# A change to a kernel

A Trainium2 kernel in raw Bass. Each change is traced through the code before it is run; then its result is given, and at the end why.

## The inputs

From the reference program:

~~~python
kernel_name = 'mk_flamingo_gated_d2_seqx_r8_5d1c3a'
~~~

The reference program's inputs, by name, type and shape:

~~~text
x: float32 [64, 64, 256]
ctx_2048: float32 [64, 64, 256]
g_xattn: float32 [2]
g_ffn: float32 [2]
L0_xattn_Wq: float32 [256, 256]
L0_xattn_bq: float32 [256]
L0_xattn_Wk: float32 [256, 256]
L0_xattn_bk: float32 [256]
L0_xattn_Wv: float32 [256, 256]
L0_xattn_bv: float32 [256]
L0_xattn_Wo: float32 [256, 256]
L0_xattn_bo: float32 [256]
L0_ffn_gate_w: float32 [16, 256]
L0_ffn_gate_b: float32 [16]
L0_ffn_w1: float32 [16, 176, 256]
L0_ffn_b1: float32 [16, 176]
L0_ffn_w2: float32 [16, 256, 176]
L0_ffn_b2: float32 [16, 256]
L0_ffn_w3: float32 [16, 176, 256]
L0_ffn_b3: float32 [16, 176]
L0_ffn_ws1: float32 [352, 256]
L0_ffn_bs1: float32 [352]
L0_ffn_ws2: float32 [256, 352]
L0_ffn_bs2: float32 [256]
L0_ffn_ws3: float32 [352, 256]
L0_ffn_bs3: float32 [352]
L1_xattn_w: float32 [256]
L1_xattn_u: float32 [256]
L1_ffn_gate_weight: float32 [64, 256]
L1_ffn_gate_up_weights: float32 [64, 256, 192]
L1_ffn_down_weights: float32 [64, 96, 256]
~~~

## The kernel

This version passes the check below. Parts that the changes do not touch are left out, as marked.

~~~python
from contextlib import ExitStack
import concourse.bass as bass
from concourse import mybir
F32 = mybir.dt.float32
BF16 = mybir.dt.bfloat16
I32 = mybir.dt.int32
U32 = mybir.dt.uint32
ALU = mybir.AluOpType
ACT = mybir.ActivationFunctionType
AX = mybir.AxisListType.X
P = 128
D = 256
KC = D // P
NTOK = 64 * 64
NT = NTOK // P
GT = 4
GS = GT * P
NG = NTOK // GS
HEADS = 16
HD = D // HEADS
TB = P // HD
NN = GS // TB
BR = P // HEADS
BC = NN // BR
SEQ = 64
GB = GS // SEQ
EPS = 1e-5
LOW = -1e38
HS = 352
HSP = [128, 128, 96]
CHOICES = 8
TD = 16
YB = 8
HB = 4
NB = TD // HB
WB = 8
CH1 = CHOICES + 1
META = CHOICES + 2 * CH1
RW = D + META
RS = NB
SUM_ROOM = 8
SUM_ROOM0 = 10
YR = {"a": 13, "b": YB}
IX = 32
FAR = 4096
ROUND = 12582912.0
VT = YB
VE = 2 * VT
class Layer:
    def __init__(self, name, experts, top, hidden, chunks, bias):
        self.name, self.E, self.K, self.H, self.NC, self.bias = name, experts, top, hidden, chunks, bias
        self.MH = hidden // chunks
        self.tiles = -(-(NTOK * top // P + experts - 1) // TD) * TD
        self.up0 = 2 * KC * hidden
        self.W = self.up0 + chunks * D
        self.bits = (experts - 1).bit_length()
L0 = Layer("a", 16, 6, 176, 2, True)
L1 = Layer("b", 64, 8, 96, 1, False)
MT = max(L0.tiles, L1.tiles)
UNITS = KC * NG
GROUP_STEPS = 24
STAGGER = 3
MIX0 = 70
KEYS0 = MIX0 - 6
ROWS0 = MIX0 + 19
# ... lines 66 to 71 stand in the diff
    qkv_d = nc.dram_tensor("qkv_d", (NG, 3, D, GS), F32).ap()
    o_d = nc.dram_tensor("o_d", (NG, D, GS), F32).ap()
    x_d = nc.dram_tensor("x_d", (P, NT * D), F32).ap()
    xs_d = {L.name: nc.dram_tensor(f"xs_{L.name}", (L.tiles * P, RW), F32).ap() for L in (L0, L1)}
    void_d = nc.dram_tensor("void_d", (VE * P, RW), F32).ap()
    y_d = {L.name: nc.dram_tensor(f"y_{L.name}", (NTOK * CHOICES + VE * P, D), F32).ap() for L in (L0, L1)}
    ctx = ExitStack()
    with ctx:
        names = {}
        def sb_in(stack):
            def sb(name, shape, dt=F32):
                names[name] = names.get(name, 0) + 1
                return stack.enter_context(nc.sbuf_tensor(f"{name}_{names[name]}", shape, dt))
            return sb
        def sem(name):
            return ctx.enter_context(nc.semaphore(name))
        sb = sb_in(ctx)
        big = NT * D * 4
        x_res = nc.alloc_sbuf_tensor_at("x_res", [P, NT, D], F32, offset=nc.sbuf_top - big)
        q_room = 3 * HEADS * NN * 4
        q_first = nc.alloc_sbuf_tensor_at("q_pad0", [P, 3 * HEADS, NN], F32, offset=nc.sbuf_top - big - q_room)
        ident = sb("ident", [P, P])
        ones = sb("ones", [P, P])
        ones_h = sb("ones_h", [P, P], BF16)
        before = sb("before", [P, P], BF16)
        tgate = sb("tgate", [P, 4])
        stats = sb("stats", [P, NT, 6])
        mean = sb("mean", [P, NT])
        rstd = sb("rstd", [P, NT])
        mean_v = sb("mean_v", [P, NT])
        tmp_t = sb("tmp_t", [P, NT])
        slot_of = sb("slot_of", [P, NT, CHOICES], I32)
        tile_no = sb("tile_no", [P, MT + HB])
        lane = sb("lane", [P, 1])
        tail = sb("tail", [P, NT, CH1 + 1])
        tile_w = sb("tile_w", [1, MT // 4], I32)
        need_w = sb("need_w", [1, MT // HB], I32)
        first_open = sb("first_open", [P, NG])
        place = {L.name: sb(f"place_{L.name}", [1, 4]) for L in (L0, L1)}
        tile_ef = sb("tile_ef", [P, MT])
        h_y = sb("h_y", [P, YB, D])
        e_xT = h_y[:].rearrange("p (s c a) d -> p s c (a d)", s=2, c=KC)
        ps = ctx.enter_context(nc.psum_tensor("ps", [P, 8, 512], F32))
        with ExitStack() as st:
            s_ = sb_in(st)
            k_diag = [s_(f"k_diag{s}", [P, TB, HEADS, NN]) for s in range(2)]
            k_end = nc.sbuf_base
            v_diag = s_("v_diag", [P, TB, HD, NN])
            bo_row = s_("bo_row", [P, D])
            a_base = nc.sbuf_base
            q_pad = [q_first, s_("q_pad1", [P, 3 * HEADS, NN])]
            probs = s_("probs", [P, 2, BC * P])
            pT_pad = s_("pT_pad", [P, NN, 3 * HEADS])
            o_nm = s_("o_nm", [P, BC * P])
            oT = s_("oT", [P, 2, HEADS, NN])
            smax = s_("smax", [P, BC * TB])
            rsum = s_("rsum", [P, 2, BC * TB])
            assert nc.sbuf_base <= nc.sbuf_top - big - q_room
        with ExitStack() as st:
            s_ = sb_in(st)
            s_("diagonals", [P, (a_base - nc.sbuf_base) // 4])
            n_x = s_("n_x", [P, 2, GT, D])
            a_w = s_("a_w", [P, 3 * KC, D])
            a_b = s_("a_b", [P, 3 * KC])
            a_ctx = s_("a_ctx", [P, 2, KC, GS])
            a_xT = s_("a_xT", [P, 2, KC, GS])
            a_kv = s_("a_kv", [P, 2, 2 * KC, GS])
            a_q = s_("a_q", [P, KC, GS])
            assert nc.sbuf_base <= nc.sbuf_top - big - q_room, (nc.sbuf_base, nc.sbuf_top - big - q_room)
        def routing(s_, E, late=None):
            s_late = late or s_
            r = dict(
                p=s_("r_p", [P, GT, E]), hot=s_("r_hot", [P, GT, E]),
                ge=s_("r_ge", [P, GT, E]), s=s_("r_s", [P, GT, E]), m=s_("r_m", [P, GT, E], BF16),
                t1=s_("r_t1", [P, GT]), t2=s_("r_t2", [P, GT]), val=s_("r_val", [P, GT, CHOICES]),
                idx=s_("r_idx", [P, GT, CHOICES], U32), sl=s_("r_sl", [P, GT, CHOICES]), ie=s_("r_ie", [P, E]),
                cnt=[s_(f"r_cnt{i}", [P, E]) for i in range(2)], K=[s_(f"r_K{i}", [P, E]) for i in range(2)],
                end=[s_(f"r_end{i}", [P, E]) for i in range(2)], off=s_("r_off", [P, E]), base=s_("r_base", [P, E]),
                lim=s_("r_lim", [P, E]), up=s_("r_up", [P, E]), new=s_("r_new", [P, E]), d=s_("r_d", [P, E]),
                dg=s_("r_dg", [P, E]), on=s_("r_on", [P, E]), endc=s_("r_endc", [P, NG]),
                acc=s_late("r_acc", [P, MT]), acc_h=s_late("r_acc_h", [P, MT], BF16), fl=s_late("r_fl", [P, MT]),
                word=s_late("r_word", [1, MT // 4]))
            return r
        with ExitStack() as st:
            s_ = sb_in(st)
            s_("h_x", [P, NB, HB, RW])
            r_l = {"a": routing(s_, L0.E)}
            r_by = s_("r_by", [P, GT, L0.E])
            hot4 = s_("hot4", [P, GT, L0.K, L0.E])
            hot4p = s_("hot4p", [P, GT, L0.K, L0.E])
            r_gb = s_("r_gb", [P, L0.E])
            e_g0 = s_("e_g0", [P, KC, L0.E])
            e_w1 = s_("e_w1", [P, KC, HS])
            e_w3 = s_("e_w3", [P, KC, HS])
            e_w2 = s_("e_w2", [P, 3, D])
            e_b = s_("e_b", [P, 6])
            e_bs2 = s_("e_bs2", [P, D])
            e_z = s_("e_z", [P, 2, 2 * D])
            e_sg = s_("e_sg", [P, 2, GS])
            e_h = s_("e_h", [P, 3, GS])
            d_base = nc.sbuf_base
            d_w = s_("d_w", [P, KC, D])
            d_o = s_("d_o", [P, 2, KC, GS])
            g0_end = nc.sbuf_base
# ... lines 176 to 182 stand in the diff
            with ExitStack() as st1:
                s1 = sb_in(st1)
                h_l = {"b": small(s1, L1)}
                h_xT = s1("h_xT", [P, 2, KC, P])
                h_h = s1("h_h", [P, 2, L1.H])
                h_hT = s1("h_hT", [P, 2, L1.NC, P])
                s_b = s1("s_b", [P, CHOICES // 2 * D])
                s_x = s1("s_x", [P, 2, D])
                w1_base = nc.sbuf_top - L1.E * L1.W * 4 - 256
                assert nc.sbuf_base <= w1_base
                s1("gap1", [P, (w1_base - nc.sbuf_base) // 4])
                w_all1 = s1("w_all1", [P, L1.E * L1.W])
            with ExitStack() as st1:
                s1 = sb_in(st1)
                late_base = [None]
                with ExitStack() as st2:
                    s2 = sb_in(st2)
                    s2("r_room", [P, (8896 + 32) // 4])
                    late_base[0] = nc.sbuf_base
                    h_pair = s2("h_pair", [P, 2, 2 * D])
                    h_l["a"] = small(s2, L0)
                    h_h0 = s2("h_h0", [P, 2, L0.NC, L0.MH + 1])
                    h_y2 = s2("h_y2", [P, YR["a"] - YB, D])
                    k_base = nc.sbuf_base
                    h_c = s2("h_c", [P, 2, L0.K * D])
                    if nc.sbuf_base < d_base:
                        s2("gap2", [P, (d_base - nc.sbuf_base) // 4])
                    h_e = s2("h_e", [P, 2, HB, RW])
                    if nc.sbuf_base < g0_end:
                        s2("gap3", [P, (g0_end - nc.sbuf_base) // 4])
                    b_sel = s2("b_sel", [P, L0.E, P], BF16)
                    b_row = s2("b_row", [P, 2 * L0.H], BF16)
                    with ExitStack() as st3:
                        s3 = sb_in(st3)
                        b_f = s3("b_f", [P, 2, 2 * L0.H])
                        b_h = s3("b_h", [P, 2 * L0.H], BF16)
                    unit_base = nc.sbuf_base
                    w_k = [s2(f"w_k{c}", [P, GB, SEQ + 1]) for c in range(KC)]
                    w_o = [s2(f"w_o{c}", [P, GB, SEQ + 1]) for c in range(KC)]
                    w_a = [s2(f"w_a{c}", [P, GB, SEQ + 1]) for c in range(KC)]
                    w_e = [s2(f"w_e{c}", [P, GB, SEQ + 1]) for c in range(KC)]
                    w_q = [s2("w_q0", [P, GB, SEQ + 1])]
                    w0_base = nc.sbuf_top - big - L0.E * L0.W * 4
                    assert nc.sbuf_base <= w0_base, (nc.sbuf_base, w0_base)
                    if nc.sbuf_base < w0_base:
                        s2("gap4", [P, (w0_base - nc.sbuf_base) // 4])
                    w_all0 = s2("w_all0", [P, L0.E * L0.W])
                    assert nc.sbuf_base == nc.sbuf_top - big
                    xg = s2("xg", [P, XG, GT, D])
                    w_n1 = s2("w_n1", [P, GT, D])
                    w_q.append(s2("w_q1", [P, GB, SEQ + 1]))
                    w_dec = s2("w_dec", [P, KC, GB, SEQ + 1])
                    w_v = s2("w_v", [P, KC, GS])
                    w_xT = s2("w_xT", [P, KC, GS])
                    e_g1 = s2("e_g1", [P, KC, L1.E])
                    w_wu = s2("w_wu", [P, 2 * KC])
                    w_half = s2("w_half", [P, 2 * KC])
                    assert nc.sbuf_base <= nc.sbuf_top, (nc.sbuf_base, nc.sbuf_top)
                with ExitStack() as st2:
                    s2 = sb_in(st2)
                    def late(name, shape, dt=F32):
                        t = nc.alloc_sbuf_tensor_at(name, shape, dt, offset=late_base[0])
                        late_base[0] += -(-shape[1] * (2 if dt == BF16 else 4) // 32) * 32
                        return t
                    r0_base = late_base[0]
                    r_l["b"] = routing(s2, L1.E, late)
                    assert nc.sbuf_base <= r0_base, (nc.sbuf_base, r0_base)
# ... lines 250 to 253 left out
        with ExitStack() as st:
            s_ = sb_in(st)
            s_("h_x", [P, NB, HB, RW])
# ... lines 257 to 259 left out
        x_ring = {"a": [h_e[:, m] for m in range(2)] + [h_x[:, m] for m in range(SL1, NB)],
                  "b": [h_x[:, m] for m in range(NB - 1)]}
# ... lines 262 to 268 left out
        assert sum(void_parts) * VT == L1.tiles
# ... lines 270 to 333 left out
        for L in (L0, L1):
            n = L.name
            lay[n] = dict(
                row_st=row_st if L is L0 else row_st1, slots=NB if L is L0 else SL1,
# ... lines 338 to 343 left out
                s_done=sem(f"s_done{n}"),
                h_done=sem(f"h_done{n}"),
                ht_done=sem(f"ht_done{n}"),
                ht_ready=sem(f"ht_ready{n}") if L is L1 else None,
                d_done=sem(f"d_done{n}"),
                y_done=sem(f"y_done{n}"),
                y_st=y_st, y0=0 if L is L0 else 16 * (L0.tiles // YR["a"]),
            )
        sx_in = sem("sx_in")
        s_done = sem("s_done")
# ... lines 354 to 417 left out
        halves = [h_x[:, NB - 1].rearrange("p j c -> p (j c)")[:, 0:CHOICES // 2 * D], s_b[:]]
# ... lines 419 to 425 left out
        def voids_landed(eng, g):
            eng.wait_ge(void0_st[g % 2], 16 * sum(voids_of(i + 1) - voids_of(i) for i in range(2 + g % 2, g + 1, 2)))
        def voids1_landed(eng, g):
            eng.wait_ge(void1_st[g % 2], void10 + 16 * sum(void_parts[g % 2:g + 1:2]))
# ... lines 430 to 433 left out
        def wait_stage(eng, name):
            eng.wait_ge(stage_done, sum(ended_by[s] for s in stages[:stages.index(name) + 1]))
# ... lines 436 to 438 left out
        def result_buffer(L, i):
            first = len(y_first[L.name])
            return y_first[L.name][i] if i < first else y_ring[L.name][(i - first) % YR[L.name]]
# ... lines 442 to 448 left out
        def results_landed(eng, L, tiles=None):
# ... lines 450 to 456 left out
        def _(sp):
# ... lines 458 to 568 left out
            def token_in(t):
                if t % GT == 0:
                    results_landed(sp, L1, tiles_of_groups(L1, t // GT + 1))
                if t:
                    sp.wait_ge(s_done, t)
# ... lines 574 to 583 left out
            def slots(L):
# ... lines 585 to 589 left out
                if L is L1:
# ... lines 591 to 593 left out
                def dispatched_from(m):
                    if L is L0 and m < 2:
                        sp.wait_ge(op_done, NG)
                    elif L is L0:
                        sp.wait_ge(row_st[m], 16 * GT * L0.K * (NG // NB))
# ... lines 599 to 602 left out
                sp.wait_ge(need_ready, 1 if L is L0 else 2)
                for m in range(-(-(MIX_STEPS + 1) // HB) + nb - 1 if L is L0 else max(n, max(load_at) + 1)):
                    if m < n:
                        if m >= nb:
                            sp.wait_ge(q["t_done"], HB * (m - nb + 1) + (0 if L is L0 else 2))
# ... lines 608 to 613 left out
                    if L is L0:
# ... lines 615 to 620 left out
            def default_copy1(i):
                part = next(k for k in range(NG) if i < sum(void_parts[:k + 1]))
# ... lines 623 to 673 left out
            sp.wait_ge(s_done, NT - GT)
# ... lines 675 to 685 left out
        w_count = {"a": L0.E // 4, "b": L0.E // 4 + sum(-(-(e1 - e0) // WB) for e0, e1 in weight_parts)}
        @block.gpsimd
        def _(pool):
# ... lines 689 to 767 left out
            def store(L, i):
                pool.wait_ge(lay[L.name]["y_done"], i + 1 if L is L0 else i + YB + 1)
                pool.sem_inc(spacer, 1)
                pool.indirect_dma_start(
                    y_d[L.name], bass.IndirectOffsetOnAxis(ap=h_l[L.name]["ix"][:, i % IX:i % IX + 1], axis=0),
                    result_buffer(L, i), None).then_inc(result_stored(L, i), 16)
# ... lines 774 to 788 left out
        def _(pe):
# ... lines 790 to 889 left out
            def turned(L, g):
                pe.wait_ge(g_norm, done[L.name] + g + 1)
                for j in range(GT):
                    for c in range(KC):
                        m = pe.transpose(ps[:, turn_bank[L.name] + c, j * P:(j + 1) * P], h_x[:, g % NB, j, c * P:(c + 1) * P],
# ... lines 895 to 970 left out
            def experts(L, w_all):
                q = lay[L.name]
                h1 = L.H // L.NC
# ... lines 974 to 980 left out
                                         rows[:, s % HB, c * P:(c + 1) * P], ident[:])
                    m.then_inc(q["t_done"], 1)
                def up(i, s, e):
                    pe.wait_ge(q["t_ready"], i + 3)
                    for c in range(KC):
                        m = pe.matmul(ps[:, 2 + s % 2, 0:2 * L.H], h_xT[:, s % 2, c, :],
                                      w_all[:, bass.ds(e * L.W + c * 2 * L.H, 2 * L.H)],
                                      start=(c == 0), stop=(c == KC - 1))
                    m.then_inc(q["u_done"], 1)
                def turn(i, s):
                    pe.wait_ge(q["h_done"], i + 3)
                    for j in range(L.NC):
                        m = pe.transpose(ps[0:h1, 4 + s % 2, j * P:(j + 1) * P],
                                         h_h[:, s % 2, j * h1:(j + 1) * h1], ident[:])
                    m.then_inc(q["ht_done"], 1)
                def down(i, s, e):
                    pe.wait_ge(q["ht_ready"], i + 3)
                    pe.wait_ge(q["y_done"], i + YB - 1)
                    for j in range(L.NC):
                        w = h1 + (1 if L.bias and j == 0 else 0)
                        m = pe.matmul(ps[:, 6 + s % 2, 0:D], h_hT[0:w, s % 2, j, :],
                                      w_all[0:w, bass.ds(e * L.W + L.up0 + j * D, D)],
                                      start=(j == 0), stop=(j == L.NC - 1))
                    m.then_inc(q["d_done"], 1)
                last = [None] * 4
                def body(b, first):
                    known = list(last)
                    for s in range(TD):
                        j = TD * b + s
                        tr(j, s, b)
                        if not (first and s < 3):
                            turn(j - 3, (s - 3) % TD)
                        if not (first and s < 1):
                            up(j - 1, (s - 1) % TD, known[s + 3])
                        if s % 4 == 0:
                            known += four_experts(pe, L, TD // 4 * b + s // 4)
                        if not (first and s < 4):
                            down(j - 4, (s - 4) % TD, known[s])
                    last[:] = known[TD:]
                pe.wait_ge(w_in, 16 * w_count[L.name])
                body(0, True)
                for b in range(1, L.tiles // TD):
                    body(b, False)
                n = L.tiles
                known = last
                turn(n - 3, (n - 3) % TD)
                up(n - 1, (n - 1) % TD, known[3])
                down(n - 4, (n - 4) % TD, known[0])
                turn(n - 2, (n - 2) % TD)
                down(n - 3, (n - 3) % TD, known[1])
                turn(n - 1, (n - 1) % TD)
                down(n - 2, (n - 2) % TD, known[2])
                down(n - 1, (n - 1) % TD, known[3])
            def first_experts():
                q = lay["a"]
                h1 = L0.MH
                def tr(j):
                    nb = len(x_ring["a"])
                    if j % HB == 0:
                        pe.wait_ge(q["x_in"][j // HB % nb], 16 * (j // HB // nb) + 16)
                    for c in range(KC):
                        m = pe.transpose(ps[:, j % 2, c * P:(c + 1) * P],
                                         x_ring["a"][j // HB % nb][:, j % HB, c * P:(c + 1) * P], ident[:])
                    m.then_inc(q["t_done"], 1)
                def turn(i):
                    pe.wait_ge(q["h_done"], i + 1)
                    for k in range(L0.NC):
                        w = h1 + (1 if k == 0 else 0)
# ... lines 1049 to 1057 stand in the diff
                        m = pe.matmul(out_, h_pair[:, i % 2, c * P:(c + 1) * P],
                                      w_all0[:, bass.ds(e * L0.W + c * 2 * L0.H, 2 * L0.H)],
                                      start=False, stop=(c == KC - 1))
                    m.then_inc(q["u_done"], 1)
                def down(i, e):
                    if i >= 2:
# ... lines 1064 to 1070 stand in the diff
                pe.wait_ge(w_in, 16 * w_count["a"])
                known = []
                for j in range(MIX_STEPS):
                    if 2 <= j < L0.tiles + 6:
                        pe.wait_ge(q["t_ready"], j - 1)
                    if 0 <= j - 2 < L0.tiles:
                        up(j - 2, known[j - 2])
                    if 0 <= j - 6 < L0.tiles:
                        down(j - 6, known[j - 6])
                    if j < L0.tiles:
                        tr(j)
                    if 0 <= j - 4 < L0.tiles:
                        turn(j - 4)
                    if j < L0.tiles and j % 4 == 0:
                        known += four_experts(pe, L0, j // 4)
                    mixing(j)
            bank0, bank1 = MIX_BANKS
            def last_choices_summed():
                pe.wait_ge(k_in, 16)
                pe.wait_ge(lay["a"]["t_ready"], L0.tiles + 4)
                for h in range(2):
                    for k in range(L0.K):
                        m = pe.matmul(ps[:, h, :], ident[:], k_a[:, 2 * h:2 * h + 2, k * D:(k + 1) * D],
                                      start=(k == 0), stop=(k == L0.K - 1))
                m.then_inc(k_done, 1)
            def keys_turned(u):
                g, c = divmod(u, KC)
                pe.wait_ge(wk_xn, g + 1)
                if c == 1:
                    pe.wait_ge(wk_k, u)
                elif u:
                    pe.wait_ge(wk_yu, u)
                for j in range(GT):
                    m = pe.transpose(ps[:, bank0, j * P:(j + 1) * P], w_n1[:, j, c * P:(c + 1) * P], ident[:])
                m.then_inc(wk_tr, 1)
            def states_back(u):
                c = u % KC
                pe.wait_ge(wk_y, u + 1)
                if c == 0:
                    pe.wait_ge(wk_k, u + 2)
                else:
                    pe.wait_ge(wk_yu, u)
                for j in range(GT):
                    m = pe.transpose(ps[:, bank0, j * P:(j + 1) * P], w_y[c][:, j * P:(j + 1) * P], ident[:])
                m.then_inc(wk_yt, 1)
            def rows_turned(g, c):
                if c == 0:
                    pe.wait_ge(g_norm, NG + g + 1)
                    if g:
                        pe.wait_ge(wk_ranked, g)
                else:
                    pe.wait_ge(wk_xT, KC * g + 1)
                for j in range(GT):
                    m = pe.transpose(ps[:, bank1, j * P:(j + 1) * P],
                                     h_x[:, g % SL1, j, c * P:(c + 1) * P], ident[:])
                m.then_inc(g_tr, 1)
            def second_logits(g):
                pe.wait_ge(wk_xT, KC * (g + 1))
                for j in range(GT):
                    for c in range(KC):
                        m = pe.matmul(ps[:, bank1, j * L1.E:(j + 1) * L1.E], w_xT[:, c, j * P:(j + 1) * P],
                                      e_g1[:, c, :], start=(c == 0), stop=(c == KC - 1))
                m.then_inc(g_logit, 1)
            def mixing(j):
                if j == MIX0:
                    pe.wait_ge(wk_in, 48)
                for u, p in units_at(j):
# ... lines 1138 to 1159 left out
        def _(act):
# ... lines 1161 to 1247 left out
            def shared_gate(g, q):
# ... lines 1249 to 1252 left out
                act.activation(e_sg[0:w, n % 2, :], ps[0:w, 4 + 2 * (n % 2), :], ACT.Silu, bias=e_b[0:w, q:q + 1])\
# ... lines 1254 to 1260 left out
            def voids_in(g):
                if g >= 4:
                    voids_landed(act, g - 2)
                for i in range(voids_of(g), voids_of(g + 1)):
                    act.dma_start(default_rows[i], default_tiles[i % 2]).then_inc(void0_st[g % 2], 16)
            voids_in(2)
            deviations(L0, 1)
            turned(L0, 1)
            exponentials_of(L0, 1)
            voids_in(3)
            deviations(L0, 2)
            for g in range(NG):
                if g + 4 < NG:
                    voids_in(g + 4)
                for q in range(3):
                    shared_gate(g, q)
                if g + 2 < NG:
                    turned(L0, g + 2)
                if g + 3 < NG:
                    deviations(L0, g + 3)
                if g + 2 < NG:
                    exponentials_of(L0, g + 2)
            end_stage(act, "G0")
            def experts(L):
                q = lay[L.name]
                h1 = L.H // L.NC
                def tr(i, s):
                    act.wait_ge(q["t_done"], i + 3)
                    act.wait_ge(q["u_done"], i + 1)
                    act.copy(h_xT[:, s % 2].rearrange("p c n -> p (c n)"), ps[:, s % 2, 0:D])\
                       .then_inc(q["t_ready"], 1)
                def gate(i, s):
                    act.wait_ge(q["u_done"], i + 3)
                    act.wait_ge(q["h_done"], i + 1)
                    act.activation(h_l["b"]["sg"][:, s % 2, 0:L.H], ps[:, 2 + s % 2, 0:L.H], ACT.Silu).then_inc(q["s_done"], 1)
                def turn(i, s):
                    act.wait_ge(q["ht_done"], i + 3)
                    act.wait_ge(q["d_done"], i + 1)
                    act.copy(h_hT[0:h1, s % 2, 0:L.NC, :].rearrange("p j n -> p (j n)"),
                             ps[0:h1, 4 + s % 2, 0:L.NC * P]).then_inc(q["ht_ready"], 1)
                def body(b, first):
                    for s in range(TD):
                        j = TD * b + s
                        tr(j, s)
                        if not (first and s < 3):
                            turn(j - 3, (s - 3) % TD)
                        if not (first and s < 1):
                            gate(j - 1, (s - 1) % TD)
                act.preload_act_table(ACT.Silu)
                for b in range(L.tiles // TD):
                    body(b, b == 0)
                n = L.tiles
                turn(n - 3, (n - 3) % TD)
                gate(n - 1, (n - 1) % TD)
                turn(n - 2, (n - 2) % TD)
                turn(n - 1, (n - 1) % TD)
            def first_experts():
                q = lay["a"]
                def pair(j):
                    if j < L0.tiles:
                        act.wait_ge(q["t_done"], j + 1)
                    if j >= 2:
                        act.wait_ge(q["u_done"], min(j - 1, L0.tiles))
                    if j >= 4:
                        act.wait_ge(q["ht_done"], j - 3)
                    if j >= 6:
                        act.wait_ge(q["d_done"], j - 5)
# ... lines 1328 to 1341 stand in the diff
                        results_landed(act, L0, tiles_of_groups(L0, t // GT + 1))
                    if t >= 2:
                        act.wait_ge(t_done, t - 1)
                    act.dma_start(h_c[:, t % 2], y_tok[t // GT, :, t % GT, 0:L0.K * D]).then_inc(t_in[t % 2], 16)
                y_tok = y_d["a"][0:NTOK * CHOICES].rearrange("(g j p k) d -> g p j (k d)", j=GT, p=P, k=CHOICES)
                first_tokens = {}
                for g in range(NG - 1):
                    for i, step in enumerate((0, 0, 6, 9)):
                        first_tokens.setdefault(sums_from(g) + step, []).append(g * GT + i)
                act.preload_act_table(ACT.Silu)
                for j in range(MIX_STEPS):
                    if 0 <= j - 2 < L0.tiles:
                        gate(j - 2)
                    if 0 <= j - 6 < L0.tiles:
                        result(j - 6)
                    if j < L0.tiles + 4:
                        pair(j)
                    if j in first_tokens:
                        for t in first_tokens[j]:
                            token_in(t)
                    mixing(j)
            def part_of(g):
                return slice(g * GT, g * GT + GT)
            def scaled(g, dst, tiles):
                for j in tiles:
                    t = g * GT + j
                    m = act.activation(dst[:, j, 0:D], mixing_group(g)[:, j, :], ACT.Identity, bias=mean[:, t:t + 1],
                                       scale=rstd[:, t:t + 1])
                return m
            def key_deviations(g):
                act.wait_ge(wk_var, g + 1)
                act.activation(rstd[:, part_of(g)], mean_v[:, part_of(g)], ACT.Ln)
                act.drain()
                act.activation(rstd[:, part_of(g)], rstd[:, part_of(g)], ACT.Exp, scale=-0.5).then_inc(wk_std, 1)
            def row_deviations(g):
                act.wait_ge(g_var, NG + g + 1)
                act.activation(rstd[:, part_of(g)], mean_v[:, part_of(g)], ACT.Ln)
                act.drain()
                act.activation(rstd[:, part_of(g)], rstd[:, part_of(g)], ACT.Exp, scale=-0.5).then_inc(g_std, 1)
            def keys_normalised(g, half):
                act.wait_ge(wk_scale, g + 1)
                if g:
                    act.wait_ge(wk_tr, KC * g)
                m = scaled(g, w_n1, (2 * half, 2 * half + 1))
                if half:
                    m.then_inc(wk_xn, 1)
            def rows_normalised(g, half):
                act.wait_ge(g_scale, g + 1)
                m = scaled(g, h_x[:, g % SL1], (2 * half, 2 * half + 1))
                if half:
                    m.then_inc(g_norm, 1)
            def by_batch(bank):
                return ps[:, bank, :].rearrange("p (b t) -> p b t", t=SEQ)
            bank0, bank1 = MIX_BANKS
            def keys_out(u):
                act.wait_ge(wk_tr, u + 1)
                act.copy(w_k[u % KC][:, :, 1:SEQ + 1], by_batch(bank0)).then_inc(wk_k, 1)
            def decays(u):
                c = u % KC
                a, e = w_a[c][:, :, 1:SEQ + 1], w_e[c][:, :, 1:SEQ + 1]
                act.wait_ge(wk_t, u + 1)
                act.activation(a, a, ACT.Exp, bias=w_wu[:, c:c + 1]).then_inc(wk_exp, 1)
                act.activation(e, e, ACT.Exp).then_inc(wk_exp, 1)
            def logarithms(u):
                act.wait_ge(wk_q, u + 1)
                act.activation(w_q[u % KC][:], w_q[u % KC][:], ACT.Ln).then_inc(wk_ln, 1)
            def shares(u):
# ... lines 1409 to 1453 left out
        def _(dve):
            dve.sem_inc(sh_h, 2)
            dve.sem_inc(lay["b"]["y_done"], YB)
            dve.sem_inc(lay["b"]["h_done"], 2)
# ... lines 1458 to 1561 left out
            def normalised_rows(L, g):
                q = lay[L.name]
                part = slice(g * GT, g * GT + GT)
                if g >= NB:
                    dve.wait_ge(q["row_st"][g % NB], 16 * GT * L.K * (g // NB))
                dve.tensor_copy(h_x[:, g % NB, :, RW - CH1 - 1:RW], tail[:, part, :])
# ... lines 1568 to 1570 left out
                for j in range(GT):
                    t = g * GT + j
                    m = dve.tensor_scalar(h_x[:, g % NB, j, 0:D], x_res[:, t, :], mean[:, t:t + 1], rstd[:, t:t + 1],
# ... lines 1574 to 1592 left out
            def first_choices(g):
                r, shape, K = r_l["a"], [P, GT, L0.E], L0.K
                ids = h_x[:, g % NB, :, D:D + CHOICES]
                weights = h_x[:, g % NB, :, D + CHOICES:D + CHOICES + K]
# ... lines 1597 to 1608 left out
                dve.tensor_tensor(hot4[:], r["ie"][:].unsqueeze(1).unsqueeze(1).to_broadcast(four),
                                  h_x[:, g % NB, :, D:D + K].unsqueeze(3).to_broadcast(four), ALU.is_equal)
# ... lines 1611 to 1643 left out
            def slots_of(L, g, parts=(0, 1, 2)):
# ... lines 1645 to 1651 left out
                if 0 in parts:
# ... lines 1653 to 1658 left out
                    if L is L1:
# ... lines 1660 to 1835 left out
            def placed(L, m, nth, h_mw, h_sum, h_ix):
                q = lay[L.name]
                dve.drain()
                if L is L0 and nth >= NB:
                    dve.wait_ge(q["y_done"], HB * (nth - NB + 1))
                dve.reduce_sum(h_sum[:, m].rearrange("p j v -> p (j v)"),
# ... lines 1842 to 1844 left out
                dve.tensor_copy(h_ix[:, at:at + HB], h_sum[:, m, :, 1]).then_inc(q["ix_ready"], 1)
                dve.drain()
            def experts():
                L = L1
                q = lay["b"]
                b = h_l["b"]
                h_ix, h_oh, h_mw, h_sum, h_sg = b["ix"], b["oh"], b["mw"], b["sum"], b["sg"]
                def hidden(i, s):
                    dve.wait_ge(q["ht_done"], i + 1)
                    dve.wait_ge(q["s_done"], i + 1)
                    dve.tensor_tensor(h_h[:, s % 2, 0:L.H], ps[:, 2 + s % 2, L.H:2 * L.H], h_sg[:, s % 2, 0:L.H], ALU.mult)\
                       .then_inc(q["h_done"], 1)
                def result(i, s):
                    result_free(dve, L, i)
                    dve.sem_inc(spacer, 1)
                    dve.wait_ge(q["d_done"], i + 3)
                    dve.tensor_scalar(result_buffer(L, i), ps[:, 6 + s % 2, 0:D],
                                      h_sum[:, s // HB, s % HB, 0:1], None, ALU.mult)\
                       .then_inc(q["y_done"], 1)
                adds_at = {}
                for t, step in sum_at["b"].items():
                    for part in range(SUM_PARTS["b"]):
                        adds_at.setdefault(step + part, []).append((t, part))
                def add_token(t, part):
                    gate = tgate[:, 3:4]
                    x_t = s_x[:, t % 2, :]
                    if part < 2:
                        a = halves[part]
                        dve.wait_ge(s_in[part], s0 + 16 * t + 16)
                        dve.tensor_tensor(a[:, 0:2 * D], a[:, 0:2 * D], a[:, 2 * D:4 * D], ALU.add)
                    elif part == 2:
                        dve.drain()
                        dve.tensor_tensor(halves[0][:, 0:2 * D], halves[0][:, 0:2 * D], halves[1][:, 0:2 * D], ALU.add)
                    elif part == 3:
                        dve.drain()
                        dve.tensor_tensor(halves[0][:, 0:D], halves[0][:, 0:D], halves[0][:, D:2 * D], ALU.add)
                    else:
                        dve.wait_ge(sx_in, 16 * t + 16)
                        dve.drain()
                        dve.scalar_tensor_tensor(x_t, halves[0][:, 0:D], gate, x_t, ALU.mult, ALU.add)\
                           .then_inc(s_done, 1)
                def body(b, first):
                    for s in range(TD):
                        j = TD * b + s
                        if not (first and s < 1):
                            hidden(j - 1, (s - 1) % TD)
                        if not (first and s < 4):
                            result(j - 4, (s - 4) % TD)
                        if s % HB == 0:
                            met(L1, j, h_oh)
                        elif s % HB == 1:
                            picked(L1, j, h_oh, h_mw)
                        elif s % HB == 2:
                            placed(L1, s // HB, j // HB, h_mw, h_sum, h_ix)
                        for t, part in adds_at.get(j, []):
                            add_token(t, part)
                dve.memset(h_oh[:], 1.0)
                dve.drain()
                body(0, True)
                for b in range(1, L.tiles // TD):
                    body(b, False)
                n = L.tiles
                hidden(n - 1, (n - 1) % TD)
                result(n - 4, (n - 4) % TD)
                result(n - 3, (n - 3) % TD)
                result(n - 2, (n - 2) % TD)
                result(n - 1, (n - 1) % TD)
            def first_experts():
                q = lay["a"]
                a = h_l["a"]
                h_ix, h_oh, h_mw, h_sum, h_sg = a["ix"], a["oh"], a["mw"], a["sum"], a["sg"]
                def hidden(i):
                    dve.wait_ge(q["s_done"], i + 1)
# ... lines 1918 to 1925 stand in the diff
                    x_t = mixing_group(t // GT)[:, t % GT, :]
                    if part < 2:
                        half, three = slice(part * 384, part * 384 + 384), slice(768 + part * 384, 1152 + part * 384)
                        dve.wait_ge(t_in[t % 2], 16 * (t // 2) + 16)
                        dve.tensor_tensor(c[:, half], c[:, half], c[:, three], ALU.add)
                    elif part < 4:
                        dve.drain()
                        dve.tensor_tensor(c[:, 0:D], c[:, 0:D], c[:, (part - 1) * D:part * D], ALU.add)
                    elif part == 4:
                        dve.drain()
                        group_in(t // GT)
                        dve.scalar_tensor_tensor(x_t, c[:, 0:D], tgate[:, 2:3], x_t, ALU.mult, ALU.add).then_inc(t_done, 1)
                    else:
                        dve.drain()
                        dve.bn_stats(stats[:, t, :], x_t)
                adds_at = {}
                for t in range(NT - GT):
                    for part in range(6):
                        step = sums_from(t // GT) + 3 + 3 * (t % GT) + part // 2
                        adds_at.setdefault(step, []).append((t, part))
                dve.memset(h_h0[:], 1.0)
                dve.memset(h_oh[:], 1.0)
                no_rows_yet(L1)
                dve.drain()
                for j in range(MIX_STEPS):
                    if 0 <= j - 3 < L0.tiles:
                        hidden(j - 3)
                    if j < L0.tiles:
                        if j % HB == 0:
                            met(L0, j, h_oh)
                        elif j % HB == 1:
                            picked(L0, j, h_oh, h_mw)
                        elif j % HB == 2:
                            placed(L0, j // HB % NB, j // HB, h_mw, h_sum, h_ix)
                    for t, part in adds_at.get(j, []):
                        add_token(t, part)
                    mixing(j)
            def group_in(g):
                dve.wait_ge(xg_in[g % XG], xg0 + 16 * (g // XG) + 16)
            def part_of(g):
                return slice(g * GT, g * GT + GT)
            def stats_of(g):
                for j in range(GT):
                    dve.bn_stats(stats[:, g * GT + j, :], mixing_group(g)[:, j, :])
            def last_choices_added():
                g = NG - 1
                x_now = mixing_group(g).rearrange("p t d -> p (t d)")
                dve.wait_ge(k_done, 1)
                group_in(g)
                dve.scalar_tensor_tensor(x_now, ps[:, 0:2, :].rearrange("p a n -> p (a n)"), tgate[:, 2:3], x_now,
                                         ALU.mult, ALU.add)
                dve.drain()
                stats_of(g)
            def key_scales(g):
                part = part_of(g)
                dve.wait_ge(wk_std, g + 1)
                dve.scalar_tensor_tensor(mean[:, part], mean[:, part], -1.0, rstd[:, part], ALU.mult, ALU.mult)\
                   .then_inc(wk_scale, 1)
            def row_scales(g):
                part = part_of(g)
                dve.wait_ge(g_std, NG + g + 1)
                dve.scalar_tensor_tensor(mean[:, part], mean[:, part], -1.0, rstd[:, part], ALU.mult, ALU.mult)\
                   .then_inc(g_scale, 1)
            def row_tails(g):
                if g >= SL1:
                    dve.wait_ge(row_st1[g % SL1], 16 * GT * L1.K * (g // SL1))
                else:
                    dve.wait_ge(row_st[g], 16 * GT * L0.K * (NG // NB))
# ... lines 1994 to 2129 left out
def kernel(**inputs):
# ... lines 2131 to 2142 left out
    exp0[:, :, 0:L0.up0] = w13.reshape(L0.E, KC, P, 2 * L0.H).transpose(0, 2, 1, 3).reshape(L0.E, P, L0.up0)
    h1 = L0.H // L0.NC
    w2 = a["L0_ffn_w2"].transpose(0, 2, 1)
    for j in range(L0.NC):
# ... lines 2147 to 2150 left out
    gu = a["L1_ffn_gate_up_weights"].reshape(L1.E, KC, P, 2 * L1.H).transpose(0, 2, 1, 3)
    exp1[:, :, 0:L1.up0] = gu.reshape(L1.E, P, L1.up0)
    exp1[:, 0:L1.H, L1.up0:L1.up0 + D] = a["L1_ffn_down_weights"]
# ... lines 2154 to 2175 left out
~~~

## The check

Each version is built for the chip and then run in the instruction-level simulator with its race detector on. The run must end, and the outputs must be finite and agree with the reference within bounds. A version can fail by a data race, a semaphore race, a deadlock, NaN or inf, wrong values, a read of memory that it has not written, or a refusal by the build. The simulator fills memory that was never written with NaN and refuses most reads of bytes that still belong to an earlier tile.

## Change 1, to the kernel above

~~~diff
--- before.py
+++ after.py
@@ -66,6 +66,8 @@
 SEND0 = MIX0 + 42
 XG = 3
 SL1 = 2
+UP_BANKS = (2, 3, 5)
+DOWN_BANK = 4
 MIX_BANKS = (6, 7)
 def flamingo(nc, x, ctxT, gates, wqkvT, bqkv, woT, bo, gate0T, gate0b, exp0, exp0b, sh1T, sh3T, sh2T, shb, bs2,
              wkv_w, wkv_u, gate1T, exp1, out):
@@ -176,7 +178,7 @@
             assert g0_end <= k_end
         def small(s_, L):
             return dict(ix=s_("h_ix", [P, IX], I32), oh=s_("h_oh", [P, HB, CH1]), mw=s_("h_mw", [P, HB, 2, CH1]),
-                        sum=s_("h_sum", [P, NB, HB, 2]), sg=s_("h_sg", [P, 2, L.H]))
+                        sum=s_("h_sum", [P, NB, HB, 2]), sg=s_("h_sg", [P, 3 if L is L0 else 2, L.H]))
         with ExitStack() as st:
             s_ = sb_in(st)
             h_x = s_("h_x", [P, NB, HB, RW])
@@ -1049,9 +1051,9 @@
                         m = pe.transpose(ps[0:w, i % 2, D + k * P:D + (k + 1) * P], h_h0[:, i % 2, k, 0:w], ident[:])
                     m.then_inc(q["ht_done"], 1)
                 def up(i, e):
-                    if i >= 2:
-                        pe.wait_ge(q["h_done"], i - 1)
-                    out_ = ps[:, 2 + i % 2, 0:2 * L0.H]
+                    if i >= 3:
+                        pe.wait_ge(q["h_done"], i - 2)
+                    out_ = ps[:, UP_BANKS[i % 3], 0:2 * L0.H]
                     pe.matmul(out_, b_sel[:].rearrange("p e n -> p (e n)")[:, bass.ds(e * P, P)], b_row[:],
                               start=True, stop=False)
                     for c in range(KC):
@@ -1064,7 +1066,7 @@
                         pe.wait_ge(q["y_done"], i - 1)
                     for k in range(L0.NC):
                         w = h1 + (1 if k == 0 else 0)
-                        m = pe.matmul(ps[:, 4 + i % 2, 0:D], h_pair[0:w, i % 2, D + k * P:D + (k + 1) * P],
+                        m = pe.matmul(ps[:, DOWN_BANK, i % 2 * D:(i % 2 + 1) * D], h_pair[0:w, i % 2, D + k * P:D + (k + 1) * P],
                                       w_all0[0:w, bass.ds(e * L0.W + L0.up0 + k * D, D)],
                                       start=(k == 0), stop=(k == L0.NC - 1))
                     m.then_inc(q["d_done"], 1)
@@ -1328,14 +1330,14 @@
                     act.copy(h_pair[:, j % 2, :], ps[:, j % 2, :]).then_inc(q["t_ready"], 1)
                 def gate(i):
                     act.wait_ge(q["u_done"], i + 1)
-                    if i >= 2:
-                        act.wait_ge(q["h_done"], i - 1)
-                    act.activation(h_l["a"]["sg"][:, i % 2, :], ps[:, 2 + i % 2, 0:L0.H], ACT.Silu).then_inc(q["s_done"], 1)
+                    if i >= 3:
+                        act.wait_ge(q["h_done"], i - 2)
+                    act.activation(h_l["a"]["sg"][:, i % 3, :], ps[:, UP_BANKS[i % 3], 0:L0.H], ACT.Silu).then_inc(q["s_done"], 1)
                 def result(i):
                     result_free(act, L0, i)
                     act.wait_ge(q["ix_ready"], i // HB + 1)
                     act.wait_ge(q["d_done"], i + 1)
-                    act.activation(result_buffer(L0, i), ps[:, 4 + i % 2, 0:D], ACT.Copy,
+                    act.activation(result_buffer(L0, i), ps[:, DOWN_BANK, i % 2 * D:(i % 2 + 1) * D], ACT.Copy,
                                    scale=h_l["a"]["sum"][:, i // HB % NB, i % HB, 0:1]).then_inc(q["y_done"], 1)
                 def token_in(t):
                     if t % GT == 0:
@@ -1918,8 +1920,8 @@
                     if i >= 2:
                         dve.wait_ge(q["ht_done"], i - 1)
                     dve.tensor_tensor(h_h0[:, i % 2, :, 0:L0.MH],
-                                      ps[:, 2 + i % 2, L0.H:2 * L0.H].rearrange("p (k n) -> p k n", k=L0.NC),
-                                      h_sg[:, i % 2, :].rearrange("p (k n) -> p k n", k=L0.NC), ALU.mult)\
+                                      ps[:, UP_BANKS[i % 3], L0.H:2 * L0.H].rearrange("p (k n) -> p k n", k=L0.NC),
+                                      h_sg[:, i % 3, :].rearrange("p (k n) -> p k n", k=L0.NC), ALU.mult)\
                        .then_inc(q["h_done"], 1)
                 def add_token(t, part):
                     c = h_c[:, t % 2]
~~~

### Trace

**Step 1. The hunks.**
- Constants: `UP_BANKS = (2, 3, 5)` and `DOWN_BANK = 4`.
- `small`: `h_sg` gets 3 slots for L0, and stays at 2 for L1.
- PE `up(i)`: bank `UP_BANKS[i % 3]`, wait `h_done >= i - 2` from i = 3.
- PE `down(i)`: bank 4, columns `i % 2 * D` onward. Its `y_done` wait is a context line and unchanged.
- ACT `gate(i)`: sg slot i % 3, the new up bank, wait `h_done >= i - 2`.
- ACT `result(i)`: reads half i % 2 of bank 4.
- DVE `hidden(i)`: reads the new up bank and sg slot i % 3.

**Step 2. Space for `h_sg`.** The growth is 176 * 4 = 704 bytes. Does it push anything past `w0_base`?
- With 32-byte padding, the persistent tensors through `h_y` come to 16704, and `h_x` (18048) ends at 34752.
- `r_room` of 8928 gives 43680 and `h_pair` gives 47776.
- `ix`, `oh`, `mw`, `sum` take 128 + 160 + 288 + 128 and `sg` takes 2112, giving 50592.
- `h_h0` 1440, `h_y2` 5120 and `h_c` 12288 lead to 69440; `h_e` of 9024 leads to 78464.
- On the other side, `routing` for L0 takes 6112, and `d_base` comes to 68480 and `g0_end` to 78720.

So `gap3` shrinks by the 704 bytes and `b_sel` does not move; 256 bytes remain. `h_e` still begins above `d_base` (69440 against 68736 before), so of the tensors laid out up to `g0_end` it lies over `d_w` and `d_o` only, guarded by `sp.wait_ge(op_done, NG)`. Lines 250 to 253 and 176 to 182 contain parts not printed, but these sums assume no allocation there. Space closes through `gap3`.

**Step 3. Up banks and the sg ring.** Can up(3) overwrite bank 2 while it is read? up(3) waits `h_done >= 1`, so hidden(0) is complete; hidden(0) itself waited `s_done >= 1`, so gate(0) is complete too. A middle trip: up(100) uses UP_BANKS[1] = 3 and waits 98, so hidden(97), which used index 97 % 3 = 1, is done. The last trip: up(207) has index 0, waits 205, and hidden(204) is done.

The sg slot follows the same arithmetic: gate(3) writes slot 0 after hidden(0). gate(0..2) write all three slots with no earlier reader in this loop. Each up index has its own bank, and the waits (`h_done` in `up`, `u_done` in `gate`, `s_done` in `hidden`) keep an up matmul apart from the ACT and DVE readers of that bank. The operand width `2 * L0.H` = 352 fp32 fits one bank of 512. Closed by `pe.wait_ge(q["h_done"], i - 2)`.

**Step 4. First use of bank 5.** up(2) runs at PE step 4, earlier than the old down(1) at step 7. Could a G0-stage reader still be in bank 5? Step 4 follows `t_ready >= 3`, and the ACT stream has passed its G0 loop by then. The transposes before it also wait `x_in`, whose rows exist only after routing. The left-out lines hold the exact stage waits; nothing printed shows a late reader. MIX_BANKS are 6 and 7, and the row transposes use 0 and 1, so bank 5 is not shared inside the loop.

**Step 5. The merged down bank.** Bank 4 now holds both halves: columns 0..255 for even i and 256..511 for odd i. The Trainium skill's PSUM page says that a TensorE write and a ScalarE read in one bank and quadrant at once raise a collision, even at disjoint columns. Is down(i + 1) ordered after result(i)?

First trips:
- down(0) at PE step 6 writes bank 4, columns 0..255, and raises `d_done` to 1.
- result(0) at ACT step 6 waits `d_done >= 1` and reads bank 4, columns 0..255.
- down(1) at PE step 7 has i < 2, so it makes no `y_done` wait. It writes bank 4, columns 256..511.

PE step 7 waits `t_ready >= 6`, that is pair(5), which ACT issues in step 5, before result(0) in step 6. up(5) at step 7 waits `h_done >= 3`: hidden(2), fed by gate(2) at ACT step 4. turn(2) in PE step 6 also waits only `h_done >= 3`. None of these lies behind result(0).

A middle trip, i = 40 at PE step 46: `y_done >= 39` means result(38) is done. result(39) sits in ACT step 45; `t_ready >= 45` means pair(44), of step 44. `h_done >= 42` for up(44) reaches hidden(41), gate(41), at ACT step 43. Nothing orders result(39) with down(40).

The last: down(207) at step 213 needs `y_done >= 206`, that is result(205); result(206) may still be reading bank 4.

**Step 6. Could something else hold PE back?** `four_experts` runs only on every fourth step and is a register load as far as its call shows. `mixing(j)` starts at MIX0 = 70 with its own `wk_` waits, so it cannot order steps 7 to 69. `tr(j)` waits `x_in`, a DMA semaphore. The ACT side waits for PE (`d_done`), not the reverse. Both accesses become ready on the same event, the end of down(0), after which PE does a transpose, a turn and an up before down(1). ACT may first wait in `result_free` and `ix_ready`. An overlap is therefore possible on many trips, and unordered on all of them.

In the version before, down(i) and result(i - 1) used banks 4 and 5, and the wait `i - 1` named the reader of the same bank. With one bank that wait is short by one.

**Step 7. Values.** Does `start=True` of down(1) clearing the whole bank's written bits harm down(0)? down(0) has finished both its k matmuls by then, as TensorE completes matmuls in program order, and only bits are cleared, not data. The result is numerically sound if no collision occurs. Operands remain legal: fp32 in PSUM, 256 columns, 4-byte aligned.

**Step 8. Hang.** The new waits in `up` and `gate` are weaker than before by one, and no increment was removed. No new cycle can arise.

**Step 9. Weighing.** The up ring, sg ring and space hold. The one fault is bank 4: TensorE writes half of it while ScalarE may read the other half, with `pe.wait_ge(q["y_done"], i - 1)` covering only result(i - 2). It first appears at down(1) against result(0). The forecast is a PSUM bank conflict reported as a data race; the remaining doubt is whether the check would judge disjoint columns by bytes alone.

Verdict before the run: it fails with a data race (chance of passing: 14 in 100).

### Result

The version failed with a data race.

~~~text
PsumBankConflict: PSUM bank conflict (core 0): Activation READ(ps) and the earlier PE WRITE(ps) both use PSUM bank 4, partitions 0-31, and nothing orders them: the earlier instruction is PE instruction #1851 and engine Activation is only synchronized with PE instructions through #1842.
Prior Instruction I-8466 :  PE Matmult out=[dt.float32@ps_set+2304:[[4096, 128], [1, 256]]] in=[dt.float32@w_all0_1_set:R[PE_tmp_8464][[19456, 88], [1, 256]], dt.float32@h_pair_1_set+896:[[1024, 88], [1, 128]]] start_tensor_calc=False stop_tensor_calc=True tile_size=(128, 128) tile_position=(0, 0)  update:S[d_donea]++1
Current Instruction I-30245 : ACT Activation wait:S[d_donea]>=1 out=[dt.float32@h_y_1_set:[[2048, 128], [1, 256]]] in=[dt.float32@ps_set+2048:[[4096, 128], [1, 256]], 0, dt.float32@h_sum_2_set:[[32, 128], [1, 1]], 0] func=ActivationFunctionType.Copy  update:S[y_donea]++1
~~~

## Trying a fix

Step 5 found this fault. The PE write at ps+2304, partitions 88 of `h_pair` offset 896, is down(1) with k = 1 in bank 4; the Activation read at ps+2048, waiting `d_donea` >= 1, is result(0). `down(i)` must wait for result(i - 1), from i = 1.

~~~diff
--- before.py
+++ after.py
@@ -1063,6 +1063,6 @@
                     m.then_inc(q["u_done"], 1)
                 def down(i, e):
-                    if i >= 2:
-                        pe.wait_ge(q["y_done"], i - 1)
+                    if i >= 1:
+                        pe.wait_ge(q["y_done"], i)
                     for k in range(L0.NC):
                         w = h1 + (1 if k == 0 else 0)
~~~

Waiting `y_done` >= i puts down(i) behind result(i - 1), so bank 4 has one user at a time. PE step j now needs `result(j - 7)` of ACT step j - 1, which needs only d_done of PE step j - 1. A cycle would require ACT mixing(j - 2) or a token load to need PE mixing(j); the left-out schedule makes that unlikely but unproved. Up(2) in bank 5 had already run without a report. Chance of passing: 87 in 100.

The patched version passed the check.

The run confirms that `y_done` >= i from i = 1 orders bank 4 and that no deadlock arises; the patched version was not run on a chip. It cures the fault, giving up the overlap of `down(i)` with `result(i - 1)`. "needs only d_done of PE step j - 1" is false: `result(j - 7)` also waits `ix_ready` and `result_free`, and `gate(j - 3)` before it waits `u_done`. "A cycle would require ACT mixing(j - 2) or a token load" is too narrow as well: `ix_ready` and the `h_done` wait of `gate(j - 3)` come from the DVE stream, so a cycle could also run through that stream. The forecast's view of mixing guessed at left-out lines.

## Why change 1 failed

The Trainium skill's PSUM page gives the rule that decides the case: two engines may not use one bank and quadrant at once, disjoint columns included. Before the change, `4 + i % 2` put neighbouring trips in different banks, and the wait for `result(i - 2)` covered the reader of the same bank. A chip would be harmed when the two overlap: the page measured a TensorE write against a ScalarE read as a `PSUM_COLLISION` with wrong data read.

The trace in hindsight. The forecast was right. Step 5 decided it and named the very pair; its waits recount correctly. The result settles step 9's doubt: disjoint columns are still judged by bank. The patched version keeps the up ring, the third `h_sg` slot, bank 5 and both halves of bank 4, which supports steps 2 to 4 in the simulator.

Step 6 is loose. "Both accesses become ready on the same event" is false for `down(1)`: the code also makes PE wait `t_ready` at 6 and `h_done` at 3 before it. "unordered on all of them" goes beyond the print, since the left-out part of `mixing(j)` may order some trips. That `mixing(j)` starts only at step 70 is not shown either: `units_at` is not printed and `KEYS0` is 64. "The ACT side waits for PE (`d_done`), not the reverse" is false as written: PE waits for ACT through `t_ready` and, from `down(2)`, through `y_done`, though in the printed lines of the failing version neither wait reaches `result(i - 1)`. Step 6 also guesses at `four_experts`, and step 4 at the stage waits. In step 2, that lines 176 to 182 contain parts not printed is false: the diff prints all seven, and only lines 250 to 253 are left out. Step 5's "Nothing orders result(39) with down(40)" holds for the printed lines only, for the same reason about `mixing(j)`.

To carry over. When two PSUM slots that lay in different banks are folded into halves of one bank, recount the waits so that each engine's access to one half is ordered with every other engine's access to either half in the same quadrants, since any two of TensorE, ScalarE and VectorE conflict by bank and quadrant.
